# A change to a kernel

A Trainium2 kernel in Tile for eight cores. Each change is traced through the code before it is run; then its result is given, and at the end why.

## The inputs

From the reference program:

~~~python
kernel_name = 'mk_hybrid_d1_jaxref_r4_0f58e4'
~~~

The reference program's inputs, by name, type and shape, before any split over the cores:

~~~text
L0_attn_a_x: bfloat16 [32, 512, 256]
L0_attn_a_ln1_g: bfloat16 [256]
L0_attn_a_ln1_b: bfloat16 [256]
L0_attn_a_w_qkv: bfloat16 [256, 768]
L0_attn_a_b_qkv: bfloat16 [768]
L0_attn_a_w_out: bfloat16 [256, 256]
L0_attn_a_b_out: bfloat16 [256]
L0_attn_a_ln2_g: bfloat16 [256]
L0_attn_a_ln2_b: bfloat16 [256]
L0_attn_a_w1: bfloat16 [256, 1024]
L0_attn_a_b1: bfloat16 [1024]
L0_attn_a_w2: bfloat16 [1024, 256]
L0_attn_a_b2: bfloat16 [256]
L0_attn_b_Wq: bfloat16 [256, 256]
L0_attn_b_bq: bfloat16 [256]
L0_attn_b_Wk: bfloat16 [256, 256]
L0_attn_b_bk: bfloat16 [256]
L0_attn_b_Wv: bfloat16 [256, 256]
L0_attn_b_bv: bfloat16 [256]
L0_attn_b_Wo: bfloat16 [256, 256]
L0_attn_b_bo: bfloat16 [256]
L0_ffn_expert_embeddings: bfloat16 [8, 256]
L0_ffn_first_linear: bfloat16 [8, 512, 256]
L0_ffn_second_linear: bfloat16 [8, 256, 512]
~~~

## The kernel

This version passes the check below. Parts that the changes do not touch are left out, as marked.

~~~python
import numpy as np
import ml_dtypes
from concourse import mybir
import concourse.bass as bass
from concourse.ap import dram_disjoint_views
BF = mybir.dt.bfloat16
F32 = mybir.dt.float32
U32 = mybir.dt.uint32
I32 = mybir.dt.int32
ACT = mybir.ActivationFunctionType
ALU = mybir.AluOpType
AX = mybir.AxisListType
EPS = 1e-5
G8 = [list(range(8))]
CAP = 2048.0
def input_shard_spec():
    return {}
def _consts():
    bf = ml_dtypes.bfloat16
    i = np.arange(128)
    ident = np.eye(128, dtype=np.float32).astype(bf)
    tri = (i[:, None] <= i[None, :]).astype(np.float32).astype(bf)
# ... lines 23 to 25 left out
    cmask = cm.reshape(128, 512).astype(bf)
# ... lines 27 to 39 left out
    hma = np.zeros((128, 8), np.float32)
# ... lines 41 to 48 left out
    def g(r, k):
        return 8 * k + (r if k % 2 == 0 else 7 - r)
    gm = np.zeros((8, 48), np.float32)
    for c in range(8):
        for r in range(8):
            for k in range(2):
                for k2 in range(2):
                    gm[c, k * 16 + r * 2 + k2] = 1.0 if g(r, k2) < g(c, k) else 0.0
            gm[c, 32 + r] = 1.0 if g(r, 2) < g(c, 2) else 0.0
            gm[c, 40 + r] = 1.0 if g(r, 3) < g(c, 3) else 0.0
    return dict(ident=ident, tri=tri, cmask=cmask, alibi=alibi, gm=gm,
                small=np.concatenate([hma, hmb, qcb], 1))
def bc(ap, n, axis):
    v = ap.unsqueeze(axis)
    shp = list(v.shape)
    shp[axis] = n
    return v.broadcast_to(shp)
def kernel(tc, ins, outs):
    nc = tc.nc
    out = outs[0]
    I = {k[3:]: v[tuple(slice(None) for _ in v.shape)] for k, v in ins.items()}
    C = _consts()
    D = {k: nc.inline_tensor(v, "cst_" + k) for k, v in C.items()}
# ... lines 72 to 74 left out
    with es:
        wp = es.enter_context(tc.sbuf_pool(name="wp", bufs=1))
        t1 = es.enter_context(tc.sbuf_pool(name="t1", bufs=1))
        t2 = es.enter_context(tc.sbuf_pool(name="t2", bufs=2))
        t4 = es.enter_context(tc.sbuf_pool(name="t4", bufs=4))
        mo = es.enter_context(tc.sbuf_pool(name="mo", bufs=2))
        t3 = es.enter_context(tc.sbuf_pool(name="t3", bufs=3))
        mo4 = es.enter_context(tc.sbuf_pool(name="mo4", bufs=4))
        pmm = es.enter_context(tc.psum_pool(name="pmm", bufs=2))
        psc = es.enter_context(tc.psum_pool(name="psc", bufs=2))
        pac = es.enter_context(tc.psum_pool(name="pac", bufs=1))
        ppo = es.enter_context(tc.psum_pool(name="ppo", bufs=1))
        def mmt(shape, dt=F32):
            return pmm.tile(shape, dt, name="mm", tag="mm")
        def sct():
            return psc.tile([128, 2, 512], F32, name="sc", tag="sc")
        def act_(shape, dt=F32):
            return pac.tile(shape, dt, name="ac", tag="ac")
        def pot(shape, dt=F32):
            return ppo.tile(shape, dt, name="po", tag="po")
        xin = wp.tile([128, 16, 256], BF, name="xin")
        engs = [nc.sync, nc.scalar]
        def xload(k):
            off = (pid + 8 * k) if k % 2 == 0 else (8 * k + 7 - pid)
            nc.sync.dma_start(out=xin[:, 4 * k:4 * k + 4, :],
                              in_=I["attn_a_x"][bass.ds(off, 1), :, :].rearrange("a (t p) c -> p (a t) c", p=128))
        def load(name, shape, src, eng=nc.scalar, dt=BF):
            t = wp.tile(shape, dt, name=name)
            eng.dma_start(out=t[:], in_=src)
            return t
        xload(0)
        ident = load("ident", [128, 128], D["ident"][:, :])
        colsb = wp.tile([128, 32], BF, name="colsb")
        nc.vector.memset(colsb[:], 0.0)
        ncol = [0]
        def colload(src, n, eng=nc.scalar):
            c0 = ncol[0]
            ncol[0] += n
            eng.dma_start(out=colsb[:, c0:c0 + n], in_=src.rearrange("(k p) -> p k", p=128))
            return c0
        cols = wp.tile([128, 32], F32, name="cols")
        with nc.allow_non_contiguous_dma(reason="tiny bias columns"):
            c_g1 = colload(I["attn_a_ln1_g"], 2)
            c_b1 = colload(I["attn_a_ln1_b"], 2)
            c_qk = colload(I["attn_a_b_qkv"][0:512], 4)
            wqkv = load("wqkv", [128, 2, 768], I["attn_a_w_qkv"].rearrange("(k p) n -> p k n", p=128), eng=nc.sync)
            nc.vector.tensor_copy(cols[:, 0:8], colsb[:, 0:8])
            small = load("small", [128, 13], D["small"][:, :], dt=F32)
            cmask = load("cmask", [128, 512], D["cmask"][:, :])
            xload(1)
            c_g2 = colload(I["attn_a_ln2_g"], 2)
            c_b2 = colload(I["attn_a_ln2_b"], 2)
            c_f1 = colload(I["attn_a_b1"], 8)
            c_bq = ncol[0]
            c_bk = c_bq + 4
            for a in range(4):
                for (c0, nm) in ((c_bq, "attn_b_bq"), (c_bk, "attn_b_bk")):
                    nc.sync.dma_start(out=colsb[32 * a:32 * a + 16, c0:c0 + 4],
                                      in_=I[nm].rearrange("(g a d) -> a d g", g=4, a=4)[a])
            c_bv = c_bk + 4
            nc.sync.dma_start(out=colsb[:, c_bv:c_bv + 2], in_=I["attn_b_bv"].rearrange("(k p) -> p k", p=128))
            nc.vector.tensor_copy(cols[:, 8:32], colsb[:, 8:32])
        hma, hmb, qcb = small[:, 0:8], small[:, 8:12], small[:, 12:13]
        bva = wp.tile([128, 256], BF, name="bva")
        nc.scalar.dma_start(out=bva[:], in_=bc(I["attn_a_b_qkv"][512:768], 128, 0))
        brow = wp.tile([1, 3, 256], BF, name="brow")
        nc.scalar.dma_start(out=brow[:, 0, :], in_=bc(I["attn_a_b_out"], 1, 0))
        nc.scalar.dma_start(out=brow[:, 1, :], in_=bc(I["attn_a_b2"], 1, 0))
        nc.scalar.dma_start(out=brow[:, 2, :], in_=bc(I["attn_b_bo"], 1, 0))
        ones = wp.tile([128, 128], BF, name="ones")
        nc.vector.memset(ones[:], 1.0)
        wo_a = wp.tile([128, 2, 256], BF, name="wo_a")
        for par in range(2):
            nc.scalar.dma_start(out=wo_a[:, par, :],
                                in_=I["attn_a_w_out"].rearrange("(hp r d) c -> r hp d c", r=2, d=16)[par])
        w1 = load("w1", [128, 2, 1024], I["attn_a_w1"].rearrange("(k p) n -> p k n", p=128))
        w2 = load("w2", [128, 8, 256], I["attn_a_w2"].rearrange("(k p) n -> p k n", p=128))
        tri = load("tri", [128, 128], D["tri"][:, :])
        embn = load("embn", [8, 256], I["ffn_expert_embeddings"][:, :])
        gmt = wp.tile([128, 48], F32, name="gmt")
        nc.sync.dma_start(out=gmt[:], in_=D["gm"][bass.ds(pid, 1), :].broadcast_to([128, 48]))
        xload(2)
        xload(3)
        negh = wp.tile([128, 4], F32, name="negh")
        nc.vector.memset(negh[:], -0.5)
        econ = wp.tile([128, 4], F32, name="econ")
        nc.vector.memset(econ[:], 2.718281828459045)
        iot = wp.tile([128, 8], F32, name="iot")
        nc.gpsimd.iota(iot[:], pattern=[[1, 8]], base=0, channel_multiplier=0, allow_small_or_imprecise_dtypes=True)
        X = wp.tile([128, 16, 256], F32, name="X")
        W1T = wp.tile([128, 8, 2, 512], BF, name="W1T")
        W2T = wp.tile([128, 8, 4, 256], BF, name="W2T")
        embT = wp.tile([128, 2, 8], BF, name="embT")
        wqk = wp.tile([128, 2, 2, 16, 32], BF, name="wqk")
        wv_b = wp.tile([128, 2, 256], BF, name="wv_b")
        wo_b = wp.tile([128, 2, 256], BF, name="wo_b")
        kadd = wp.tile([128, 4, 512], BF, name="kadd")
        qadd = wp.tile([128, 4], F32, name="qadd")
        SA, SB = 352, 160
        NA, NB = 8 * SA, 8 * SB
        xs = [[nc.dram_tensor("moe_xs%d%d" % (i, j), [n, 256], BF, kind="Internal") for j, n in enumerate((NA, NB))] for i in range(2)]
        ys = [[nc.dram_tensor("moe_ys%d%d" % (i, j), [n, 256], BF, kind="Internal") for j, n in enumerate((NA, NB))] for i in range(2)]
        hs = [[nc.dram_tensor("moe_hs%d%d" % (i, j), [512, 256], BF, kind="Internal") for j in range(4)] for i in range(2)]
        def late_consts():
            pe_ = mmt([128, 2, 8], BF)
            for kc in range(2):
                nc.tensor.transpose(pe_[:, kc, :], embn[:, kc * 128:(kc + 1) * 128], ident[0:8, 0:8])
            nc.vector.tensor_copy(embT[:], pe_[:])
            zt = wp.tile([128, 256], BF, name="zt")
            nc.gpsimd.memset(zt[:], 0.0)
            for i in range(2):
                for j, n in enumerate((NA, NB)):
                    nc.sync.dma_start(out=xs[i][j].rearrange("(p j) c -> p j c", p=128), in_=bc(zt[:], n // 128, 1))
            yield
        def b_consts():
            nc.sync.dma_start(out=wv_b[:], in_=I["attn_b_Wv"].rearrange("(k p) n -> p k n", p=128))
            nc.sync.dma_start(out=wo_b[:], in_=I["attn_b_Wo"].rearrange("(k p) n -> p k n", p=128))
            nc.sync.dma_start(out=kadd[:], in_=D["alibi"][:, :, :])
            nc.gpsimd.memset(wqk[:], 0.0)
            for i, nm in enumerate(("Wq", "Wk")):
                ws = t2.tile([128, 2, 256], BF, name="ws", tag="yt")
                nc.sync.dma_start(out=ws[:], in_=I["attn_b_" + nm].rearrange("(k p) n -> p k n", p=128))
                for kc in range(2):
                    nc.gpsimd.tensor_copy(wqk[:, i, kc, :, 0:16], ws[:, kc, :].rearrange("p (h d) -> p h d", d=16))
                yield
            for g in range(4):
                nc.gpsimd.tensor_scalar(kadd[:, g, :], kadd[:, g, :], cols[:, c_bk + g:c_bk + g + 1], None, op0=ALU.add)
                yield
            nc.vector.tensor_scalar(qadd[:], cols[:, c_bq:c_bq + 4], qcb, None, op0=ALU.add)
            pb = act_([1, 256])
            for kc in range(2):
                nc.tensor.matmul(pb[:], colsb[:, c_bv + kc:c_bv + kc + 1], wo_b[:, kc, :], start=kc == 0, stop=False)
            nc.tensor.matmul(pb[:], ones[0:1, 0:1], brow[:, 2, :], start=False, stop=True)
            bvr = wp.tile([1, 2, 256], BF, name="bvr")
            nc.vector.tensor_copy(bvr[:, 0, :], pb[:])
            nc.vector.tensor_tensor(bvr[:, 1, :], pb[:], bvr[:, 0, :], op=ALU.subtract)
            B3.append(bvr)
            yield
        B3 = []
        def prep_expert(e):
            s1 = t2.tile([128, 4, 256], BF, name="s1", tag="xg")
            nc.sync.dma_start(out=s1[:], in_=I["ffn_first_linear"][e].rearrange("(c p) h -> p c h", p=128))
            s2 = t2.tile([128, 2, 512], BF, name="s2", tag="yt")
            nc.sync.dma_start(out=s2[:], in_=I["ffn_second_linear"][e].rearrange("(c p) i -> p c i", p=128))
            p1 = mmt([128, 2, 512], BF)
            for hc in range(2):
                for ic in range(4):
                    nc.tensor.transpose(p1[:, hc, ic * 128:(ic + 1) * 128], s1[:, ic, hc * 128:(hc + 1) * 128], ident[:])
            nc.scalar.copy(W1T[:, e], p1[:])
            yield
            p2 = mmt([128, 4, 256], BF)
            for hc in range(2):
                for ic in range(4):
                    nc.tensor.transpose(p2[:, ic, hc * 128:(hc + 1) * 128], s2[:, hc, ic * 128:(ic + 1) * 128], ident[:])
            nc.vector.tensor_copy(W2T[:, e], p2[:])
            yield
        def weave(main, n_main, fillers):
            total = sum(n for _, n in fillers)
            chain = (s for gen, _ in fillers for s in gen)
            done = 0
            for i, _ in enumerate(main):
                want = total * (i + 1) // n_main
                while done < want:
                    if next(chain, "end") == "end":
                        break
                    done += 1
            for _ in chain:
                pass
        def run(*gens):
            for gen in gens:
                for _ in gen:
                    pass
        def stats(src4, tag):
            st = t2.tile([128, 4, 6], F32, name="st" + tag)
            mv = mo4.tile([128, 4, 2], F32, name="mv" + tag)
            for t in range(4):
                nc.vector.bn_stats(st[:, t, :], src4[:, t, :])
                nc.vector.bn_aggr(mv[:, t, :], st[:, t, :])
            return mv
        def rsq(var, tag):
            a = t2.tile([128, 4], F32, name="rs_" + tag)
            nc.vector.tensor_scalar(a[:], var, EPS, None, op0=ALU.add)
            r = mo4.tile([128, 4], F32, name="rr_" + tag)
            nc.gpsimd.tensor_tensor(r[:], a[:], negh[:], op=ALU.pow)
            return r
        def norm(src4, m, r, tag):
            h = t2.tile([128, 4, 256], BF, name="h" + tag)
            for t in range(4):
                nc.vector.tensor_scalar(h[:, t, :], src4[:, t, :], m[:, t:t + 1], r[:, t:t + 1],
                                        op0=ALU.subtract, op1=ALU.mult)
            return h
        def transT(src):
            pt = mmt([128, 2, 512], BF)
            for kc in range(2):
                for t in range(4):
                    nc.tensor.transpose(pt[:, kc, t * 128:(t + 1) * 128], src[:, t, kc * 128:(kc + 1) * 128], ident[:])
            return pt
        def scaled_T(h, gcol, bcol, tag):
            hT = t2.tile([128, 2, 512], BF, name=tag)
            pt = transT(h)
            nc.vector.tensor_scalar(hT[:, 0, :], pt[:, 0, :], cols[:, gcol:gcol + 1], cols[:, bcol:bcol + 1],
                                    op0=ALU.mult, op1=ALU.add)
            nc.scalar.activation(hT[:, 1, :], pt[:, 1, :], ACT.Identity, bias=cols[:, bcol + 1:bcol + 2],
                                 scale=cols[:, gcol + 1:gcol + 2])
            return hT
        class St:
            pass
        L1 = [St() for _ in range(4)]
        L3 = [St() for _ in range(4)]
        def qb_half(s, hf):
            QB = t2.tile([128, 2, 4, 8, 64], BF, name="QB", tag="QB")
            for g in range(2):
                for h in range(8):
                    nc.vector.tensor_scalar(QB[:, g, :, h, :], s.qt[:, g, hf * 256:hf * 256 + 256].rearrange("p (b q) -> p b q", q=64),
                                            hma[:, h:h + 1], None, op0=ALU.mult)
            s.QB.append(QB)
        def front1(k):
            s = L1[k]
            x4 = xin[:, 4 * k:4 * k + 4, :]
            s.mv = mv = stats(x4, "a")
            s.r1 = r1 = rsq(mv[:, :, 1], "a")
            yield
            v2 = t2.tile([128, 4], F32, name="v2")
            nc.vector.tensor_mul(v2[:], r1[:], r1[:])
            nc.vector.tensor_mul(v2[:], v2[:], mv[:, :, 1])
            r2 = rsq(v2[:], "b")
            rr = t2.tile([128, 4], F32, name="rr")
            nc.vector.tensor_mul(rr[:], r1[:], r2[:])
            h = norm(x4, mv[:, :, 0], rr, "a")
            yield
            hT = scaled_T(h, c_g1, c_b1, "hT")
            s.KT = KT = t2.tile([128, 2, 576], BF, name="KT")
            nc.gpsimd.memset(KT[:, :, 0:64], 0.0)
            s.qt = t2.tile([128, 2, 512], BF, name="qt1")
            s.QB = []
            yield
            for g in range(2):
                pq = mmt([128, 512])
                for kc in range(2):
                    nc.tensor.matmul(pq[:], wqkv[:, kc, g * 128:(g + 1) * 128], hT[:, kc, :], start=kc == 0, stop=kc == 1)
                nc.scalar.activation(s.qt[:, g, :], pq[:], ACT.Identity, bias=cols[:, c_qk + g:c_qk + g + 1])
                yield
                pk = mmt([128, 512])
                for kc in range(2):
                    nc.tensor.matmul(pk[:], wqkv[:, kc, 256 + g * 128:256 + (g + 1) * 128], hT[:, kc, :], start=kc == 0, stop=kc == 1)
                nc.scalar.activation(KT[:, g, 64:576], pk[:], ACT.Identity, bias=cols[:, c_qk + 2 + g:c_qk + 3 + g])
                yield
            s.VA = VA = t2.tile([128, 4, 8, 33], BF, name="VA")
            s.VS = VS = t2.tile([128, 4, 8, 33], BF, name="VS")
            nc.gpsimd.memset(VA[:, :, :, 16], 1.0)
            nc.gpsimd.memset(VS[0:64, 0], 0.0)
            nc.gpsimd.memset(VS[0:64, 0, :, 16], 1.0)
            for t in range(4):
                pv = act_([128, 256])
                for kc in range(2):
                    nc.tensor.matmul(pv[:], hT[:, kc, t * 128:(t + 1) * 128], wqkv[:, kc, 512:768], start=kc == 0, stop=kc == 1)
                pv4 = pv[:].rearrange("p (h r d) -> p r h d", r=2, d=16)
                bv4 = bva[:].rearrange("p (h r d) -> p r h d", r=2, d=16)
                nc.vector.tensor_tensor(VA[:, t, :, 0:16], pv4[:, 0], bv4[:, 0], op=ALU.add)
                nc.vector.tensor_tensor(VA[:, t, :, 17:33], pv4[:, 1], bv4[:, 1], op=ALU.add)
                yield
            nc.sync.dma_start(out=VS[64:128, :], in_=VA[0:64, :])
            nc.sync.dma_start(out=VS[0:64, 1:4], in_=VA[64:128, 0:3])
            qb_half(s, 0)
            yield
        N_F1 = 12
        def main1(k):
            s = L1[k]
            s.R = R = t2.tile([128, 8, 8, 16], BF, name="Ra")
            for b in range(8):
                if b == 2:
                    qb_half(s, 1)
                QB = s.QB[b // 4]
                S = sct()
                for g in range(2):
                    nc.tensor.matmul(S[:, g, :], ident[:], cmask[:], start=True, stop=False)
                    nc.tensor.matmul(S[:, g, :], s.KT[:, g, b * 64:b * 64 + 128], QB[:, g, b % 4].rearrange("p h q -> p (h q)"),
                                     start=False, stop=True)
                Pt = t2.tile([128, 2, 512], BF, name="Pt", tag="P")
                nc.scalar.activation(Pt[:], S[:], ACT.Exp)
                po = pot([128, 8, 33]) if b % 2 == 0 else act_([128, 8, 33])
                V = s.VS[:, b // 2] if b % 2 == 0 else s.VA[:, b // 2]
                for hp in range(8):
                    nc.tensor.matmul(po[:, hp, :], Pt[:, hp // 4, (hp % 4) * 128:(hp % 4) * 128 + 128], V[:, hp, :], start=True, stop=True)
                rc = t2.tile([128, 8], F32, name="rca")
                nc.vector.reciprocal(rc[:], po[:, :, 16])
                nc.vector.tensor_tensor(R[0:64, b], po[0:64, :, 0:16], bc(rc[0:64], 16, 2), op=ALU.mult)
                nc.vector.tensor_tensor(R[64:128, b], po[64:128, :, 17:33], bc(rc[64:128], 16, 2), op=ALU.mult)
                yield
        def back1(k):
            s = L1[k]
            x4 = xin[:, 4 * k:4 * k + 4, :]
            X4 = X[:, 4 * k:4 * k + 4, :]
            xp = t1.tile([128, 4, 256], F32, name="xp")
            for t in range(4):
                nc.gpsimd.tensor_scalar(xp[:, t, :], x4[:, t, :], s.mv[:, t, 0:1], s.r1[:, t:t + 1],
                                        op0=ALU.subtract, op1=ALU.mult)
            pt = mmt([128, 8, 128], BF)
            for b in range(8):
                nc.tensor.transpose(pt[:, b, :], s.R[:, b].rearrange("p h d -> p (h d)"), ident[:])
            OT = t2.tile([128, 2, 512], BF, name="OT")
            nc.vector.tensor_copy(OT[:, 0, :].rearrange("p (b q) -> p b q", q=64), pt[:, :, 0:64])
            nc.scalar.copy(OT[:, 1, :].rearrange("p (b q) -> p b q", q=64), pt[:, :, 64:128])
            yield
            x2 = xp
            for t in range(4):
                pj = act_([128, 256])
                for par in range(2):
                    nc.tensor.matmul(pj[:], OT[:, par, t * 128:(t + 1) * 128], wo_a[:, par, :], start=par == 0, stop=False)
                nc.tensor.matmul(pj[:], ones[0:1, :], brow[:, 0, :], start=False, stop=True)
                nc.vector.tensor_tensor(x2[:, t, :], pj[:], xp[:, t, :], op=ALU.add)
                yield
            mv = stats(x2, "c")
            r = rsq(mv[:, :, 1], "c")
            h = norm(x2, mv[:, :, 0], r, "a")
            for t in range(4):
                nc.gpsimd.tensor_tensor(X4[:, t, :], x2[:, t, :], x4[:, t, :], op=ALU.add)
            yield
            h2T = scaled_T(h, c_g2, c_b2, "hT")
            yield
            G = [t3.tile([128, 4, 512], BF, name="G", tag="G") for _ in range(2)]
            for ic in range(8):
                pg = mmt([128, 512])
                for kc in range(2):
                    nc.tensor.matmul(pg[:], w1[:, kc, ic * 128:(ic + 1) * 128], h2T[:, kc, :], start=kc == 0, stop=kc == 1)
                nc.scalar.activation(G[ic // 4][:, ic % 4, :], pg[:], ACT.Gelu, bias=cols[:, c_f1 + ic:c_f1 + ic + 1])
            yield
            for t in range(4):
                pf = act_([128, 256])
                for ic in range(8):
                    nc.tensor.matmul(pf[:], G[ic // 4][:, ic % 4, t * 128:(t + 1) * 128], w2[:, ic, :], start=ic == 0, stop=False)
                nc.tensor.matmul(pf[:], ones[0:1, :], brow[:, 1, :], start=False, stop=True)
                nc.vector.tensor_tensor(X4[:, t, :], pf[:], X4[:, t, :], op=ALU.add)
                yield
        N_B1 = 12
        def front3(k):
            s = L3[k]
            X4 = X[:, 4 * k:4 * k + 4, :]
            mv = stats(X4, "a")
            r = rsq(mv[:, :, 1], "a")
            h = norm(X4, mv[:, :, 0], r, "a")
            yield
            hT = t2.tile([128, 2, 512], BF, name="hT")
            pt = transT(h)
            nc.scalar.copy(hT[:, 0, :], pt[:, 0, :])
            nc.vector.tensor_copy(hT[:, 1, :], pt[:, 1, :])
            yield
            s.QK = QK = t2.tile([128, 2, 4, 512], BF, name="QK", tag="QB")
            s.Vb = Vb = t2.tile([128, 4, 16, 17], BF, name="Vb", tag="VA")
            nc.gpsimd.memset(Vb[:, :, :, 16], 1.0)
            def qk(g):
                pq = mmt([128, 512])
                for kc in range(2):
                    nc.tensor.matmul(pq[:], wqk[:, 0, kc, 4 * g:4 * g + 4, :].rearrange("p h d -> p (h d)"), hT[:, kc, :], start=kc == 0, stop=kc == 1)
                nc.vector.tensor_scalar(QK[:, 0, g, :], pq[:], qadd[:, g:g + 1], None, op0=ALU.add)
                pk = mmt([128, 512])
                for kc in range(2):
                    nc.tensor.matmul(pk[:], wqk[:, 1, kc, 4 * g:4 * g + 4, :].rearrange("p h d -> p (h d)"), hT[:, kc, :], start=kc == 0, stop=kc == 1)
                nc.vector.tensor_tensor(QK[:, 1, g, :], pk[:], kadd[:, g, :], op=ALU.add)
            qk(0)
            yield
            for t in range(4):
                pv = act_([128, 256])
                for kc in range(2):
                    nc.tensor.matmul(pv[:], hT[:, kc, t * 128:(t + 1) * 128], wv_b[:, kc, :], start=kc == 0, stop=kc == 1)
                nc.vector.tensor_copy(Vb[:, t, :, 0:16], pv[:].rearrange("p (h d) -> p h d", d=16))
                yield
            for g in range(1, 4):
                qk(g)
                yield
        N_F3 = 10
        def mask3(s, g):
            QM = t3.tile([128, 4, 512], BF, name="QM", tag="G")
            for a in range(4):
                nc.vector.tensor_scalar(QM[:, a, :], s.QK[:, 0, g, :], hmb[:, a:a + 1], None, op0=ALU.mult)
            s.QM.append(QM)
        def main3(k):
            s = L3[k]
            s.Ob = Ob = t2.tile([128, 4, 256], BF, name="Ob", tag="VS")
            s.QM = []
            mask3(s, 0)
            for g in range(4):
                po = pot([128, 4, 4, 17])
                for a in range(4):
                    if a == 2 and g < 3:
                        mask3(s, g + 1)
                    QM = s.QM[g]
                    Pt = t2.tile([128, 4, 512], BF, name="Pb", tag="P")
                    for c in range(2):
                        S = sct()
                        for j in range(2):
                            kt = 2 * c + j
                            nc.tensor.matmul(S[:, j, :], s.QK[:, 1, g, kt * 128:(kt + 1) * 128], QM[:, a, :], start=True, stop=True)
                        nc.scalar.activation(Pt[:, 2 * c:2 * c + 2, :], S[:], ACT.Exp)
                    for q in range(4):
                        for kt in range(4):
                            nc.tensor.matmul(po[:, q, a, :], Pt[:, kt, q * 128:(q + 1) * 128], s.Vb[:, kt, 4 * g + a, :], start=kt == 0, stop=kt == 3)
                    yield
                rc = t2.tile([128, 4, 4], F32, name="rcb")
                nc.vector.reciprocal(rc[:], po[:, :, :, 16])
                for q in range(4):
                    nc.vector.tensor_tensor(Ob[:, q, 64 * g:64 * g + 64].rearrange("p (a d) -> p a d", d=16), po[:, q, :, 0:16],
                                            bc(rc[:, q, :], 16, 2), op=ALU.mult)
        def back3(k):
            s = L3[k]
            X4 = X[:, 4 * k:4 * k + 4, :]
            pt = transT(s.Ob)
            OT = t2.tile([128, 2, 512], BF, name="OT")
            nc.vector.tensor_copy(OT[:], pt[:])
            yield
            bvr = B3[0]
            for t in range(4):
                pj = act_([128, 256])
                for kc in range(2):
                    nc.tensor.matmul(pj[:], OT[:, kc, t * 128:(t + 1) * 128], wo_b[:, kc, :], start=kc == 0, stop=False)
                nc.tensor.matmul(pj[:], ones[0:1, :], bvr[:, 0, :], start=False, stop=False)
                nc.tensor.matmul(pj[:], ones[0:1, :], bvr[:, 1, :], start=False, stop=True)
                nc.vector.tensor_tensor(X4[:, t, :], pj[:], X4[:, t, :], op=ALU.add)
                yield
        N_B3 = 5
        class Moe:
            pass
        def moe_begin(mi):
            M = Moe()
            M.mi = mi
            M.cnt = mo.tile([128, 4, 8], F32, name="cnt")
            M.wk, M.cum, M.idx, M.oh, M.lpos = ([None] * 4 for _ in range(5))
            M.wsp = [None] * 4
            M.sc = [[], []]
            M.flb = mo.tile([128, 4], BF, name="flb")
            M.fli = mo.tile([128, 6], I32, name="fli")
            return M
        def route(M, k):
# ... lines 508 to 512 left out
            h = t2.tile([128, 4, 256], BF, name="hm")
            xn = t1.tile([128, 4, 256], F32, name="xn")
            lo = t1.tile([128, 4, 256], BF, name="lo")
# ... lines 516 to 521 left out
            hT = t1.tile([128, 2, 512], BF, name="hTm")
            loT = t1.tile([128, 2, 512], BF, name="loT")
# ... lines 524 to 533 left out
            lg = t2.tile([128, 4, 8], F32, name="lg")
            nc.vector.tensor_copy(lg[:], pl[:])
            yield
            m8 = t2.tile([128, 4, 8], F32, name="m8")
            ix = t2.tile([128, 4, 8], U32, name="ix")
# ... lines 539 to 541 left out
            ixf = t2.tile([128, 4, 2], F32, name="ixf")
            nc.vector.tensor_copy(ixf[:], ix[:, :, 0:2])
            dd = t2.tile([128, 4], F32, name="dd")
            nc.vector.tensor_sub(dd[:], m8[:, :, 1], m8[:, :, 0])
            ee = t2.tile([128, 4], F32, name="ee")
            nc.gpsimd.tensor_tensor(ee[:], econ[:], dd[:], op=ALU.pow)
            oh = mo4.tile([128, 2, 4, 8], F32, name="oh")
# ... lines 549 to 552 left out
            dn = t2.tile([128, 4], F32, name="dn")
            nc.vector.tensor_scalar(dn[:], ee[:], 1.0, None, op0=ALU.add)
            pr = t2.tile([128, 4, 2], F32, name="pr")
            nc.vector.reciprocal(pr[:, :, 0], dn[:])
            nc.vector.tensor_mul(pr[:, :, 1], pr[:, :, 0], ee[:])
            onp = t2.tile([128, 4, 2], F32, name="onp")
            nc.vector.tensor_scalar(onp[:], pr[:], 0.0, None, op0=ALU.is_gt)
            wk = mo4.tile([128, 4, 8], F32, name="wk")
            tmp = t2.tile([128, 4, 8], F32, name="tmpw")
# ... lines 562 to 564 left out
            on = t2.tile([128, 4, 8], BF, name="on")
# ... lines 566 to 574 left out
            cum = mo4.tile([128, 4, 8], F32, name="cum")
# ... lines 576 to 582 left out
        def slots(M, k, h, cum, oh, ixf, onp):
            S = SA if k < 2 else SB
            j = 0 if k < 2 else 1
            lc = mo4.tile([128, 4, 8], F32, name="lc")
# ... lines 587 to 591 left out
            pp = t2.tile([128, 2, 4, 8], F32, name="pp")
            nc.vector.tensor_tensor(pp[:], oh[:], bc(lc[:], 2, 1), op=ALU.mult)
            ps_ = t2.tile([128, 2, 4], F32, name="ps_")
            nc.vector.tensor_reduce(ps_[:], pp[:], axis=AX.X, op=ALU.add)
            inb = mo4.tile([128, 2, 4], F32, name="inb")
            nc.vector.tensor_scalar(inb[:], ps_[:], float(S), None, op0=ALU.is_le)
            nc.vector.tensor_tensor(inb[:], inb[:], onp[:].rearrange("p t s -> p s t"), op=ALU.mult)
            fi = t2.tile([128, 2, 4], F32, name="fi")
            nc.vector.scalar_tensor_tensor(fi[:], ixf[:].rearrange("p t s -> p s t"), float(S), ps_[:], op0=ALU.mult, op1=ALU.add)
            fs = t2.tile([128, 2, 4], F32, name="fs")
            nc.vector.tensor_scalar(fs[:], inb[:], -100000.0, 99999.0, op0=ALU.mult, op1=ALU.add)
            nc.vector.tensor_add(fs[:], fs[:], fi[:])
            si = t2.tile([128, 2, 4], U32, name="si")
# ... lines 605 to 607 left out
            gi = mo4.tile([128, 2, 4], U32, name="gi")
# ... lines 609 to 618 left out
        N_R = 10
        def gather_counts(M, src, n, name):
            ev = mo.tile([128, 8, n], F32, name=name)
            with tc.collective(replica_groups=G8, shared_outs=[ev[:]], sems=1) as cc:
                (recv,) = cc.sems
                inc = cc.remote_dma_broadcast_einops(ev[:], src, remote_sem=recv, repeat="R p f -> S p R f")
                cc.wait_inc(recv, inc, acquire=[ev[:]])
            return ev
        def live(M, k, ofs):
# ... lines 628 to 631 left out
            if k < 3:
                pp = t2.tile([128, 2, 4, 8], F32, name="pp")
                nc.vector.tensor_tensor(pp[:], M.oh[k][:], bc(wk[:], 2, 1), op=ALU.mult)
                wsp = mo4.tile([128, 2, 4], F32, name="wsp")
# ... lines 636 to 639 left out
                fl = t2.tile([128, 1], F32, name="fl")
                nc.vector.tensor_reduce(fl[:], wk[:].rearrange("p t e -> p (t e)"), axis=AX.X, op=ALU.max)
                nc.vector.tensor_scalar(M.flb[:, k:k + 1], fl[:], 0.0, None, op0=ALU.is_gt)
        def flags(M, k0, k1):
            pf = act_([128, 4])
            nc.tensor.matmul(pf[:, k0:k1], ones[:], M.flb[:, k0:k1], start=True, stop=True)
            nc.vector.tensor_copy(M.fli[:, k0:k1], pf[:, k0:k1])
            with nc.allow_low_precision(reason="integer counts"):
                nc.vector.tensor_reduce(M.fli[:, 4 + k0 // 2:5 + k0 // 2], pf[:, k0:k1], axis=AX.X, op=ALU.add)
        def exchange01(M):
            M.ev = ev = gather_counts(M, M.cnt[:, 0:2, :].rearrange("p k e -> p (k e)"), 16, "ev01")
            yield
            evv = ev[:].rearrange("p r (k e) -> p e (r k)", e=8)
            for k in range(2):
                of8 = t2.tile([128, 8, 16], F32, name="of8")
                nc.vector.tensor_tensor(of8[:], evv, bc(gmt[:, 16 * k:16 * k + 16], 8, 1), op=ALU.mult)
                ofs = t2.tile([128, 8], F32, name="ofs")
                nc.vector.tensor_reduce(ofs[:], of8[:], axis=AX.X, op=ALU.add)
                live(M, k, ofs[:])
                yield
            M.tot = mo.tile([128, 8], F32, name="tot")
            nc.vector.tensor_reduce(M.tot[:], evv, axis=AX.X, op=ALU.add)
            flags(M, 0, 2)
            yield
        def exchange2(M):
            ev = gather_counts(M, M.cnt[:, 2, :], 8, "ev2")
            yield
            evv = ev[:].rearrange("p r e -> p e r")
            of8 = t2.tile([128, 8, 8], F32, name="of8")
            nc.vector.tensor_tensor(of8[:], evv, bc(gmt[:, 32:40], 8, 1), op=ALU.mult)
            ofs = t2.tile([128, 8], F32, name="ofs")
            nc.vector.tensor_reduce(ofs[:], of8[:], axis=AX.X, op=ALU.add)
            nc.vector.tensor_add(ofs[:], ofs[:], M.tot[:])
            live(M, 2, ofs[:])
            s2 = t2.tile([128, 8], F32, name="s2t")
            nc.vector.tensor_reduce(s2[:], evv, axis=AX.X, op=ALU.add)
            nc.vector.tensor_add(M.tot[:], M.tot[:], s2[:])
            al = t2.tile([128, 1], F32, name="al")
            nc.vector.tensor_reduce(al[:], M.tot[:], axis=AX.X, op=ALU.min)
            nc.vector.tensor_scalar(M.flb[:, 3:4], al[:], CAP, None, op0=ALU.is_lt)
            flags(M, 2, 4)
            yield
        N_X1, N_X2 = 4, 2
        def expert(M, j, e):
            mi = M.mi
            S = (SA, SB)[j]
            nt, rem = S // 128, S % 128
            r0 = e * S
            xg = t2.tile([128, 3, 256], BF, name="xg", tag="xg")
# ... lines 689 to 695 left out
            xT = t2.tile([128, 2, S], BF, name="xT", tag="xT")
            nc.vector.tensor_copy(xT[:], pt[:])
            yield
            HT = t2.tile([128, 4, S], BF, name="HTs", tag="HT")
# ... lines 700 to 710 left out
            yt = t2.tile([128, 3, 256], BF, name="yt", tag="yt")
# ... lines 712 to 723 left out
        N_E = 6
        def experts(M, j, es_, busy_act=False):
            for e in es_:
                M.busy_act = busy_act
                for _ in expert(M, j, e):
                    yield
                    M.busy_act = busy_act
        def dense(M, k):
            X4 = X[:, 4 * k:4 * k + 4, :]
            h = t2.tile([128, 4, 256], BF, name="hm")
            nc.sync.dma_start(out=h[:], in_=hs[M.mi][k].rearrange("(t p) c -> p t c", p=128))
            hT = t1.tile([128, 2, 512], BF, name="hTm")
            pt = transT(h)
            nc.vector.tensor_copy(hT[:], pt[:])
            with tc.For_i(0, 8) as e:
                HT = t3.tile([128, 4, 512], BF, name="HTr", tag="G")
# ... lines 740 to 744 left out
                for t in range(4):
# ... lines 746 to 748 left out
                    wcol = t2.tile([128, 1], F32, name="wcol")
                    nc.vector.tensor_copy(wcol[:], M.wk[k][:, t, bass.ds(e, 1)])
                    nc.vector.scalar_tensor_tensor(X4[:, t, :], py[:], wcol[:], X4[:, t, :], op0=ALU.mult, op1=ALU.add)
        def flag(M, c):
            return nc.values_load(M.fli[0:1, c:c + 1], min_val=0, max_val=256, skip_runtime_bounds_check_because="sum of at most two counts of at most 128")
        def rare01(M):
            with tc.If(flag(M, 4) > 0):
                for k in range(2):
                    with tc.If(flag(M, k) > 0):
                        dense(M, k)
        def rare23(M):
            with tc.If(flag(M, 5) > 0):
                with tc.If(flag(M, 2) > 0):
                    dense(M, 2)
                with tc.If(flag(M, 3) > 0):
                    run(route(M, 3))
                    ev = gather_counts(M, M.cnt[:, 3, :], 8, "ev2")
                    of8 = t2.tile([128, 8, 8], F32, name="of8")
                    nc.vector.tensor_tensor(of8[:], ev[:].rearrange("p r e -> p e r"), bc(gmt[:, 40:48], 8, 1), op=ALU.mult)
                    ofs = t2.tile([128, 8], F32, name="ofs")
                    nc.vector.tensor_reduce(ofs[:], of8[:], axis=AX.X, op=ALU.add)
                    nc.vector.tensor_add(ofs[:], ofs[:], M.tot[:])
                    live(M, 3, ofs[:])
                    dense(M, 3)
        def combine(M, k):
            gi = M.idx[k][0]
            j = 0 if k < 2 else 1
            for t in range(4):
                for s in range(2):
                    yg = mo4.tile([128, 256], BF, name="yg")
                    nc.gpsimd.indirect_dma_start(yg[:], None, ys[M.mi][j][:, :], bass.IndirectOffsetOnAxis(ap=gi[:, s, t:t + 1], axis=0))
                    nc.vector.scalar_tensor_tensor(X[:, 4 * k + t, :], yg[:], M.wsp[k][:, s, t:t + 1], X[:, 4 * k + t, :], op0=ALU.mult, op1=ALU.add)
                    yield
        N_C = 8
        def output(k):
            for hf in range(2):
                yo = t2.tile([128, 512], BF, name="yo")
                nc.vector.tensor_copy(yo[:], X[:, 4 * k + 2 * hf:4 * k + 2 * hf + 2, :].rearrange("p t c -> p (t c)"))
                ya = t2.tile([128, 8, 512], BF, name="ya", tag="QB")
                with tc.collective(replica_groups=G8, shared_outs=[ya[:]], sems=1) as cc:
                    (recv,) = cc.sems
                    inc = cc.remote_dma_broadcast_einops(ya[:], yo[:], remote_sem=recv, repeat="R p f -> S p R f")
                    cc.wait_inc(recv, inc, acquire=[ya[:]])
                for r in range(8):
                    g = 8 * k + (r if k % 2 == 0 else 7 - r)
                    engs[r % 2].dma_start(out=out[g, 256 * hf:256 * hf + 256, :].rearrange("(t p) c -> p t c", p=128),
                                          in_=ya[:, r, :].rearrange("p (t c) -> p t c", c=256))
        M = moe_begin(0)
        M2 = moe_begin(1)
        run(front1(0))
        weave(main1(0), 8, [(front1(1), N_F1), (late_consts(), 1)] + [(prep_expert(e), 2) for e in range(4)])
        weave(main1(1), 8, [(back1(0), N_B1), (front1(2), N_F1), (route(M, 0), N_R), (prep_expert(4), 2)])
        weave(main1(2), 8, [(back1(1), N_B1), (front1(3), N_F1), (route(M, 1), N_R)] + [(prep_expert(e), 2) for e in range(5, 8)])
        weave(main1(3), 8, [(back1(2), N_B1), (exchange01(M), N_X1), (b_consts(), 8), (experts(M, 0, range(0, 5)), 5 * N_E)])
        weave(experts(M, 0, range(5, 8)), 3 * N_E, [(back1(3), N_B1), (route(M, 2), N_R)])
        rare01(M)
        run(combine(M, 0), front3(0))
        weave(main3(0), 16, [(exchange2(M), N_X2), (combine(M, 1), N_C), (front3(1), N_F3), (experts(M, 1, range(8)), 8 * N_E)])
        rare23(M)
        weave(main3(1), 16, [(back3(0), N_B3), (combine(M, 2), N_C), (route(M2, 0), N_R), (front3(2), N_F3)])
        weave(main3(2), 16, [(back3(1), N_B3), (route(M2, 1), N_R), (front3(3), N_F3), (exchange01(M2), N_X1), (experts(M2, 0, range(2), True), 2 * N_E)])
        weave(main3(3), 16, [(back3(2), N_B3), (route(M2, 2), N_R), (exchange2(M2), N_X2), (experts(M2, 0, range(2, 8), True), 6 * N_E)])
        weave(back3(3), N_B3, [(experts(M2, 1, range(0, 4)), 4 * N_E)])
        rare01(M2)
        rare23(M2)
        run(combine(M2, 0))
        output(3)
        output(0)
        run(combine(M2, 1))
        output(1)
        run(experts(M2, 1, range(4, 8)))
        run(combine(M2, 2))
        output(2)
~~~

## The check

Each version is built for the chip and then run in the instruction-level simulator with its race detector on. The run must end, and the outputs must be finite and agree with the reference within bounds. A version can fail by a data race, a semaphore race, a deadlock, NaN or inf, wrong values, a read of memory that it has not written, or a refusal by the build. The simulator fills memory that was never written with NaN and refuses most reads of bytes that still belong to an earlier tile. Tile gives a tile its slot at its first write; tiles of one tag take their slots in the order in which the code first writes them, while other ready work may be reordered; a deadlock over slots is found when the kernel is built.

## Change 1, to the kernel above

~~~diff
--- before.py
+++ after.py
@@ -98,12 +98,12 @@
             off = (pid + 8 * k) if k % 2 == 0 else (8 * k + 7 - pid)
             nc.sync.dma_start(out=xin[:, 4 * k:4 * k + 4, :],
                               in_=I["attn_a_x"][bass.ds(off, 1), :, :].rearrange("a (t p) c -> p (a t) c", p=128))
-        def load(name, shape, src, eng=nc.scalar, dt=BF):
+        def load(name, shape, src, eng=nc.sync, dt=BF):
             t = wp.tile(shape, dt, name=name)
             eng.dma_start(out=t[:], in_=src)
             return t
         xload(0)
-        ident = load("ident", [128, 128], D["ident"][:, :])
+        ident = load("ident", [128, 128], D["ident"][:, :], eng=nc.scalar)
         colsb = wp.tile([128, 32], BF, name="colsb")
         nc.vector.memset(colsb[:], 0.0)
         ncol = [0]
@@ -119,12 +119,14 @@
             c_qk = colload(I["attn_a_b_qkv"][0:512], 4)
             wqkv = load("wqkv", [128, 2, 768], I["attn_a_w_qkv"].rearrange("(k p) n -> p k n", p=128), eng=nc.sync)
             nc.vector.tensor_copy(cols[:, 0:8], colsb[:, 0:8])
-            small = load("small", [128, 13], D["small"][:, :], dt=F32)
-            cmask = load("cmask", [128, 512], D["cmask"][:, :])
+            small = load("small", [128, 13], D["small"][:, :], dt=F32, eng=nc.scalar)
+            cmask = load("cmask", [128, 512], D["cmask"][:, :], eng=nc.scalar)
             xload(1)
-            c_g2 = colload(I["attn_a_ln2_g"], 2)
-            c_b2 = colload(I["attn_a_ln2_b"], 2)
-            c_f1 = colload(I["attn_a_b1"], 8)
+            xload(2)
+            xload(3)
+            c_g2 = colload(I["attn_a_ln2_g"], 2, nc.sync)
+            c_b2 = colload(I["attn_a_ln2_b"], 2, nc.sync)
+            c_f1 = colload(I["attn_a_b1"], 8, nc.sync)
             c_bq = ncol[0]
             c_bk = c_bq + 4
             for a in range(4):
@@ -134,18 +136,20 @@
             c_bv = c_bk + 4
             nc.sync.dma_start(out=colsb[:, c_bv:c_bv + 2], in_=I["attn_b_bv"].rearrange("(k p) -> p k", p=128))
             nc.vector.tensor_copy(cols[:, 8:32], colsb[:, 8:32])
+        hmq = wp.tile([128, 8, 64], BF, name="hmq")
+        nc.vector.tensor_copy(hmq[:], bc(small[:, 0:8], 64, 2))
         hma, hmb, qcb = small[:, 0:8], small[:, 8:12], small[:, 12:13]
         bva = wp.tile([128, 256], BF, name="bva")
-        nc.scalar.dma_start(out=bva[:], in_=bc(I["attn_a_b_qkv"][512:768], 128, 0))
+        nc.sync.dma_start(out=bva[:], in_=bc(I["attn_a_b_qkv"][512:768], 128, 0))
         brow = wp.tile([1, 3, 256], BF, name="brow")
-        nc.scalar.dma_start(out=brow[:, 0, :], in_=bc(I["attn_a_b_out"], 1, 0))
-        nc.scalar.dma_start(out=brow[:, 1, :], in_=bc(I["attn_a_b2"], 1, 0))
-        nc.scalar.dma_start(out=brow[:, 2, :], in_=bc(I["attn_b_bo"], 1, 0))
+        nc.sync.dma_start(out=brow[:, 0, :], in_=bc(I["attn_a_b_out"], 1, 0))
+        nc.sync.dma_start(out=brow[:, 1, :], in_=bc(I["attn_a_b2"], 1, 0))
+        nc.sync.dma_start(out=brow[:, 2, :], in_=bc(I["attn_b_bo"], 1, 0))
         ones = wp.tile([128, 128], BF, name="ones")
         nc.vector.memset(ones[:], 1.0)
         wo_a = wp.tile([128, 2, 256], BF, name="wo_a")
         for par in range(2):
-            nc.scalar.dma_start(out=wo_a[:, par, :],
+            nc.sync.dma_start(out=wo_a[:, par, :],
                                 in_=I["attn_a_w_out"].rearrange("(hp r d) c -> r hp d c", r=2, d=16)[par])
         w1 = load("w1", [128, 2, 1024], I["attn_a_w1"].rearrange("(k p) n -> p k n", p=128))
         w2 = load("w2", [128, 8, 256], I["attn_a_w2"].rearrange("(k p) n -> p k n", p=128))
@@ -153,8 +157,6 @@
         embn = load("embn", [8, 256], I["ffn_expert_embeddings"][:, :])
         gmt = wp.tile([128, 48], F32, name="gmt")
         nc.sync.dma_start(out=gmt[:], in_=D["gm"][bass.ds(pid, 1), :].broadcast_to([128, 48]))
-        xload(2)
-        xload(3)
         negh = wp.tile([128, 4], F32, name="negh")
         nc.vector.memset(negh[:], -0.5)
         econ = wp.tile([128, 4], F32, name="econ")
@@ -228,18 +230,19 @@
                     nc.tensor.transpose(p2[:, ic, hc * 128:(hc + 1) * 128], s2[:, hc, ic * 128:(ic + 1) * 128], ident[:])
             nc.vector.tensor_copy(W2T[:, e], p2[:])
             yield
-        def weave(main, n_main, fillers):
-            total = sum(n for _, n in fillers)
-            chain = (s for gen, _ in fillers for s in gen)
-            done = 0
+        def weave(main, n_main, *chains):
+            state = [[sum(n for _, n in c), 0, (x for gen, _ in c for x in gen)] for c in chains]
             for i, _ in enumerate(main):
-                want = total * (i + 1) // n_main
-                while done < want:
-                    if next(chain, "end") == "end":
-                        break
-                    done += 1
-            for _ in chain:
-                pass
+                for st in state:
+                    want = st[0] * (i + 1) // n_main
+                    while st[1] < want:
+                        if next(st[2], "end") == "end":
+                            st[1] = st[0]
+                            break
+                        st[1] += 1
+            alive = [st[2] for st in state]
+            while alive:
+                alive = [c for c in alive if next(c, "end") != "end"]
         def run(*gens):
             for gen in gens:
                 for _ in gen:
@@ -284,23 +287,27 @@
         def qb_half(s, hf):
             QB = t2.tile([128, 2, 4, 8, 64], BF, name="QB", tag="QB")
             for g in range(2):
-                for h in range(8):
-                    nc.vector.tensor_scalar(QB[:, g, :, h, :], s.qt[:, g, hf * 256:hf * 256 + 256].rearrange("p (b q) -> p b q", q=64),
-                                            hma[:, h:h + 1], None, op0=ALU.mult)
+                q4 = s.qt[:, g, hf * 256:hf * 256 + 256].rearrange("p (b q) -> p b q", q=64)
+                nc.vector.tensor_tensor(QB[:, g], bc(q4, 8, 2), hmq[:].unsqueeze(1).broadcast_to([128, 4, 8, 64]), op=ALU.mult)
             s.QB.append(QB)
-        def front1(k):
+        def pre1(k):
             s = L1[k]
             x4 = xin[:, 4 * k:4 * k + 4, :]
-            s.mv = mv = stats(x4, "a")
-            s.r1 = r1 = rsq(mv[:, :, 1], "a")
-            yield
+            s.mv = mv = stats(x4, "a1")
+            s.r1 = r1 = rsq(mv[:, :, 1], "a1")
             v2 = t2.tile([128, 4], F32, name="v2")
             nc.vector.tensor_mul(v2[:], r1[:], r1[:])
             nc.vector.tensor_mul(v2[:], v2[:], mv[:, :, 1])
             r2 = rsq(v2[:], "b")
-            rr = t2.tile([128, 4], F32, name="rr")
-            nc.vector.tensor_mul(rr[:], r1[:], r2[:])
-            h = norm(x4, mv[:, :, 0], rr, "a")
+            s.rr = mo4.tile([128, 4], F32, name="rr")
+            nc.vector.tensor_mul(s.rr[:], r1[:], r2[:])
+            s.nmr = mo4.tile([128, 4], F32, name="nmr")
+            nc.vector.scalar_tensor_tensor(s.nmr[:], mv[:, :, 0], -1.0, r1[:], op0=ALU.mult, op1=ALU.mult)
+            yield
+        def front1(k):
+            s = L1[k]
+            x4 = xin[:, 4 * k:4 * k + 4, :]
+            h = norm(x4, s.mv[:, :, 0], s.rr, "a")
             yield
             hT = scaled_T(h, c_g1, c_b1, "hT")
             s.KT = KT = t2.tile([128, 2, 576], BF, name="KT")
@@ -337,7 +344,7 @@
             nc.sync.dma_start(out=VS[0:64, 1:4], in_=VA[64:128, 0:3])
             qb_half(s, 0)
             yield
-        N_F1 = 12
+        N_F1 = 11
         def main1(k):
             s = L1[k]
             s.R = R = t2.tile([128, 8, 8, 16], BF, name="Ra")
@@ -352,7 +359,7 @@
                                      start=False, stop=True)
                 Pt = t2.tile([128, 2, 512], BF, name="Pt", tag="P")
                 nc.scalar.activation(Pt[:], S[:], ACT.Exp)
-                po = pot([128, 8, 33]) if b % 2 == 0 else act_([128, 8, 33])
+                po = pot([128, 8, 33])
                 V = s.VS[:, b // 2] if b % 2 == 0 else s.VA[:, b // 2]
                 for hp in range(8):
                     nc.tensor.matmul(po[:, hp, :], Pt[:, hp // 4, (hp % 4) * 128:(hp % 4) * 128 + 128], V[:, hp, :], start=True, stop=True)
@@ -365,10 +372,6 @@
             s = L1[k]
             x4 = xin[:, 4 * k:4 * k + 4, :]
             X4 = X[:, 4 * k:4 * k + 4, :]
-            xp = t1.tile([128, 4, 256], F32, name="xp")
-            for t in range(4):
-                nc.gpsimd.tensor_scalar(xp[:, t, :], x4[:, t, :], s.mv[:, t, 0:1], s.r1[:, t:t + 1],
-                                        op0=ALU.subtract, op1=ALU.mult)
             pt = mmt([128, 8, 128], BF)
             for b in range(8):
                 nc.tensor.transpose(pt[:, b, :], s.R[:, b].rearrange("p h d -> p (h d)"), ident[:])
@@ -376,19 +379,19 @@
             nc.vector.tensor_copy(OT[:, 0, :].rearrange("p (b q) -> p b q", q=64), pt[:, :, 0:64])
             nc.scalar.copy(OT[:, 1, :].rearrange("p (b q) -> p b q", q=64), pt[:, :, 64:128])
             yield
-            x2 = xp
+            x2 = t1.tile([128, 4, 256], F32, name="x2")
             for t in range(4):
                 pj = act_([128, 256])
                 for par in range(2):
                     nc.tensor.matmul(pj[:], OT[:, par, t * 128:(t + 1) * 128], wo_a[:, par, :], start=par == 0, stop=False)
                 nc.tensor.matmul(pj[:], ones[0:1, :], brow[:, 0, :], start=False, stop=True)
-                nc.vector.tensor_tensor(x2[:, t, :], pj[:], xp[:, t, :], op=ALU.add)
+                nc.vector.scalar_tensor_tensor(x2[:, t, :], x4[:, t, :], s.r1[:, t:t + 1], pj[:], op0=ALU.mult, op1=ALU.add)
                 yield
             mv = stats(x2, "c")
             r = rsq(mv[:, :, 1], "c")
             h = norm(x2, mv[:, :, 0], r, "a")
             for t in range(4):
-                nc.gpsimd.tensor_tensor(X4[:, t, :], x2[:, t, :], x4[:, t, :], op=ALU.add)
+                nc.vector.scalar_tensor_tensor(X4[:, t, :], x2[:, t, :], s.nmr[:, t:t + 1], x4[:, t, :], op0=ALU.add, op1=ALU.add)
             yield
             h2T = scaled_T(h, c_g2, c_b2, "hT")
             yield
@@ -795,27 +798,26 @@
                                           in_=ya[:, r, :].rearrange("p (t c) -> p t c", c=256))
         M = moe_begin(0)
         M2 = moe_begin(1)
-        run(front1(0))
-        weave(main1(0), 8, [(front1(1), N_F1), (late_consts(), 1)] + [(prep_expert(e), 2) for e in range(4)])
-        weave(main1(1), 8, [(back1(0), N_B1), (front1(2), N_F1), (route(M, 0), N_R), (prep_expert(4), 2)])
-        weave(main1(2), 8, [(back1(1), N_B1), (front1(3), N_F1), (route(M, 1), N_R)] + [(prep_expert(e), 2) for e in range(5, 8)])
-        weave(main1(3), 8, [(back1(2), N_B1), (exchange01(M), N_X1), (b_consts(), 8), (experts(M, 0, range(0, 5)), 5 * N_E)])
-        weave(experts(M, 0, range(5, 8)), 3 * N_E, [(back1(3), N_B1), (route(M, 2), N_R)])
+        run(pre1(0), front1(0))
+        weave(main1(0), 8, [(pre1(1), 1), (front1(1), N_F1)], [(pre1(2), 1), (pre1(3), 1), (late_consts(), 1)] + [(prep_expert(e), 2) for e in range(4)])
+        weave(main1(1), 8, [(back1(0), N_B1), (route(M, 0), N_R)], [(front1(2), N_F1), (prep_expert(4), 2), (prep_expert(5), 2)])
+        weave(main1(2), 8, [(back1(1), N_B1), (route(M, 1), N_R)], [(front1(3), N_F1), (prep_expert(6), 2), (prep_expert(7), 2)])
+        weave(main1(3), 8, [(experts(M, 0, range(8)), 8 * N_E)], [(exchange01(M), N_X1), (b_consts(), 8)])
         rare01(M)
-        run(combine(M, 0), front3(0))
-        weave(main3(0), 16, [(exchange2(M), N_X2), (combine(M, 1), N_C), (front3(1), N_F3), (experts(M, 1, range(8)), 8 * N_E)])
+        weave((x for gen in (back1(2), back1(3)) for x in gen), 2 * N_B1, [(combine(M, 0), N_C)])
+        weave(route(M, 2), N_R, [(front3(0), N_F3)])
+        weave(main3(0), 16, [(exchange2(M), N_X2), (experts(M, 1, range(8)), 8 * N_E)], [(combine(M, 1), N_C), (front3(1), N_F3)])
         rare23(M)
-        weave(main3(1), 16, [(back3(0), N_B3), (combine(M, 2), N_C), (route(M2, 0), N_R), (front3(2), N_F3)])
-        weave(main3(2), 16, [(back3(1), N_B3), (route(M2, 1), N_R), (front3(3), N_F3), (exchange01(M2), N_X1), (experts(M2, 0, range(2), True), 2 * N_E)])
-        weave(main3(3), 16, [(back3(2), N_B3), (route(M2, 2), N_R), (exchange2(M2), N_X2), (experts(M2, 0, range(2, 8), True), 6 * N_E)])
-        weave(back3(3), N_B3, [(experts(M2, 1, range(0, 4)), 4 * N_E)])
+        weave(main3(1), 16, [(back3(0), N_B3), (route(M2, 0), N_R)], [(combine(M, 2), N_C), (front3(2), N_F3)])
+        weave(main3(2), 16, [(back3(1), N_B3), (route(M2, 1), N_R), (exchange01(M2), N_X1)], [(front3(3), N_F3)])
+        weave(main3(3), 16, [(back3(2), N_B3), (route(M2, 2), N_R), (exchange2(M2), N_X2)], [(experts(M2, 0, range(8), True), 8 * N_E)])
         rare01(M2)
+        weave(back3(3), N_B3, [(experts(M2, 1, range(0, 2)), 2 * N_E)], [(combine(M2, 0), N_C)])
         rare23(M2)
-        run(combine(M2, 0))
         output(3)
         output(0)
+        run(experts(M2, 1, range(2, 8)))
         run(combine(M2, 1))
         output(1)
-        run(experts(M2, 1, range(4, 8)))
         run(combine(M2, 2))
         output(2)
~~~

### Trace

1. Hunks in order.
 - `load` defaults to `nc.sync`; `ident`, `small`, `cmask` stay on scalar. Column, bias and weight loads move to sync; `xload(2)`, `xload(3)` move earlier.
 - New `hmq` [128,8,64] BF in `wp`.
 - `weave` takes several chains and drains them round-robin.
 - `qb_half`: 16 `tensor_scalar` become two `tensor_tensor`.
 - `pre1` split from `front1`; new tags `sta1`, `mva1`, `rs_a1`, `rr_a1`, `nmr`; `rr` moves from `t2` to `mo4`; `N_F1` = 11.
 - `main1` always takes `pot`; `act_` is dropped there.
 - `back1`: `xp` is replaced by `x2`, with two `scalar_tensor_tensor` forms.
 - The schedule of weaves, `rare01` and outputs is reordered.

2. Loads. Does any reader precede its load? `cols[:, 8:32]` is copied after the `c_g2`, `c_b2`, `c_f1`, `attn_b_*` loads, still in that order in code. The column numbers do not move: 0, 2, 4, then 8, 10, 12, `c_bq` = 20, `c_bk` = 24, `c_bv` = 28, ending at 30 of 32. The queue change alone orders nothing: the Trainium skill (DMA page) says completion is not FIFO per issuing engine. The order comes from Tile's tracking of each tile's writes and reads, which covers any engine. `xin` chunks 2 and 3 are written before `pre1(2)` reads them.

3. `hmq`. It is written from `small[:, 0:8]` after `small` is loaded, broadcast to [128,8,64]. `hma`'s fill is left out; the name and its use suggest a per-head mask with a scale, 1/4 for d=16, exact in bf16. That is not printed; in any case bf16 rounding is of the same size as that of the bf16 `QB`.

4. `qb_half` shapes. `q4` is [128,4,64]; `bc(q4, 8, 2)` gives [128,4,8,64] with strides (64,0,1). `hmq[:].unsqueeze(1)` broadcast gives [128,4,8,64] with strides (0,64,1). `QB[:, g]` is [128,4,8,64], same index order (b,h,q) as the old `QB[:, g, :, h, :]`. That is three free dims per operand, and the Trainium skill (DVE operands page) gives `s3s3d3_tt` three 3-D patterns. Legal, all in SBUF.

5. `pre1`/`front1` values. r1, v2, r2 and `rr` keep their formulas. `nmr` = -mean·r1. `mva1`, `rr_a1`, `rr`, `nmr` each have four writers (k=0..3) and four slots, so none is reused before `back1(3)`. `sta1`, `rs_a1`, `v2` close within a step. `front1` yields: norm 1, scaled_T 1, g loop 4, t loop 4, last 1 = 11, agreeing with `N_F1`.

6. `back1` values. `x2` = x·r1 + pj, against the old (x−m)·r1 + pj. The row difference is the constant m·r1, which `bn_aggr` and `norm` remove. Does the residual get it back? `X4 = (x2 + nmr) + x4` restores −m·r1. Correct. Operands: `x4` SBUF, `pj` PSUM, so only one PSUM tensor; the column scalar does not count. The second form is all SBUF on vector. The removed gpsimd block filled only `xp`, and no other printed line names it.

7. PSUM. Does `pot` with one slot lock up? For b=0 PE writes `po`, vector reads `po[:, :, 16]` and both halves; b=1 needs that slot and waits for those three reads, none of which needs b=1. The chain runs to b=7 likewise. In `act_`, printed users (`front1` and `front3` pv, `back1` pj and pf, `back3` pj, `flags`, `pb`) write and read within one step, so two chains cannot hold it crosswise. Route and expert PSUM lines are left out.

8. Weave. A finished chain sets `st[1] = st[0]`; b_consts yields 7 against 8 (chain 11 against 12), which only ends early. Every chain is then drained. The generator expressions bind `c` at once.

9. `QB` slots (2). Order: Q(0,0), Q(0,1), Q(1,0), Q(1,1), Q(2,0), and so on. In main1(0), chain one has 12 steps: 12·7//8 = 10 after b=6, 12 after b=7, so Q(1,0) comes after Q(0,0)'s last read at b=3. In main1(1), chain B has 15: 15·5//8 = 9, 15·6//8 = 11, so Q(2,0) comes after b=5; Q(1,0) is last read at b=3. Closed. `QK` tiles follow one per k: QK(2) is made in main3(1), and QK(0) was last read in main3(0).

10. `Ra` slots (2), the place most exposed since `back1(2)` moved past main1(3). Ra(2) needs Ra(0), read in `back1(0)` step one during main1(1). Ra(3) needs Ra(1), read in `back1(1)` during main1(2). Ra(2) and Ra(3) then stay open together until `back1(2)` and `back1(3)`: exactly two. Closed.

11. `hT`, `ha`, `G`. In main1(1), `hT` of front1(2) is open from trip 1 to trip 5 and `h2T` of back1(0) opens at trip 2 (22·3//8 = 8): two open, two slots, and no third before both end. `ha` is open across one yield, one tile per chain. `G`: back1(2) and back1(3) run one after the other, so the first pair is read before the second is needed.

12. main1(3): 48 expert steps, six per trip, so chain A stands at an expert's last yield when b_consts writes `ws`, which is read in its own step. prep 4..7 finish by main1(2), before experts 4..7 need `W1T`, `W2T`.

13. Does `experts(M, 0)` need exchange01, now a parallel chain? Its inputs are likely `xs`, `W1T` and `W2T`; `live` gives `wk`, `wsp` and flags, which `dense`, `combine` and `rare01`/`rare23` read. Expert's body is partly left out, so this rests on the printed lines. `combine(M, 0)` follows both.

14. X order. X0: rare01(M), combine(M,0), then front3(0). X1: combine(M,1), then front3(1) in the same chain. X2: back1(2), route(M,2), rare23(M), combine(M,2), front3(2). X3: back1(3), rare23(M), front3(3), back3(3), rare23(M2), output(3). At the end X0 gets rare01(M2) and combine(M2,0) before `output(0)`; combine(M2,1) reads `ys[1][0]`, finished in main3(3); combine(M2,2) follows experts 2..7 of j=1. Each is in order.

15. `gi`, `wsp`, `oh`, `wk` (4 slots). wsp(M2,1) is the fifth; wsp(M,0) was last read by combine(M,0) before main3. gi(M2,1) likewise follows combine(M,1). Closed.

16. Space. `hmq` adds 1024 bytes; small tags add 192+64+128+128+64+128 = 704. The printed tiles come to about 206 KB before the change, so about 208,200 bytes against about 212,800. It fits with near 4.6 KB, though tiles in left-out lines cannot be counted.

17. Weighing. No fault was found. The riskiest new access is Ra(3)'s first write in main1(3) with Ra(2) still unread; `back1(1)` in main1(2)'s chain frees the slot it needs. Residual doubt lies in hidden route and expert lines and in space. The forecast is that the version passes.

Verdict before the run: it passes the check (chance of passing: 85 in 100).

### Result

The version passed the check.

## Why change 1 passed

A near version deadlocked:

~~~text
concourse.bass_interp.DeadlockException: Deadlock detected!
Tile Vb_4933 (needed by I-4934, InstMemset from kernel.py::427) is waiting for a slot of tag 'VA' of pool 't2' (bufs=2); all of that tag's slots are held by Vb_3085, Vb_3888.
Tile ac_2726 (needed by I-2727, InstMatmult from kernel.py::386) is waiting for a slot of tag 'ac' (without tag= or offset=, a tile's tag is its name) of pool 'pac' (bufs=1); all of that tag's slots are held by ac_2721.
Tile x2_2720 (needed by I-2725, InstTensorScalarPtr from kernel.py::388) is waiting for a slot of tag 'x2' (without tag= or offset=, a tile's tag is its name) of pool 't1' (bufs=1); all of that tag's slots are held by x2_2709.
[cut]
~~~

From that version to this one:

~~~diff
--- before.py
+++ after.py
@@ -805,11 +805,11 @@
         weave(main1(3), 8, [(experts(M, 0, range(8)), 8 * N_E)], [(exchange01(M), N_X1), (b_consts(), 8)])
         rare01(M)
-        weave(back1(2), N_B1, [(combine(M, 0), N_C)], [(back1(3), N_B1)])
+        weave((x for gen in (back1(2), back1(3)) for x in gen), 2 * N_B1, [(combine(M, 0), N_C)])
         weave(route(M, 2), N_R, [(front3(0), N_F3)])
         weave(main3(0), 16, [(exchange2(M), N_X2), (experts(M, 1, range(8)), 8 * N_E)], [(combine(M, 1), N_C), (front3(1), N_F3)])
         rare23(M)
         weave(main3(1), 16, [(back3(0), N_B3), (route(M2, 0), N_R)], [(combine(M, 2), N_C), (front3(2), N_F3)])
-        weave(main3(2), 16, [(back3(1), N_B3), (route(M2, 1), N_R), (exchange01(M2), N_X1)], [(front3(3), N_F3), (experts(M2, 0, range(2), True), 2 * N_E)])
-        weave(main3(3), 16, [(back3(2), N_B3), (route(M2, 2), N_R), (exchange2(M2), N_X2)], [(experts(M2, 0, range(2, 8), True), 6 * N_E)])
+        weave(main3(2), 16, [(back3(1), N_B3), (route(M2, 1), N_R), (exchange01(M2), N_X1)], [(front3(3), N_F3)])
+        weave(main3(3), 16, [(back3(2), N_B3), (route(M2, 2), N_R), (exchange2(M2), N_X2)], [(experts(M2, 0, range(8), True), 8 * N_E)])
         rare01(M2)
         weave(back3(3), N_B3, [(experts(M2, 1, range(0, 2)), 2 * N_E)], [(combine(M2, 0), N_C)])
~~~

The easiest place to break is the pair `back1(2)` and `back1(3)`, now put side by side. Each makes `x2 = t1.tile(...)`, and `t1` has `bufs=1`; each also takes `pj = act_([128, 256])` from `pac`, also `bufs=1`. `x2` lives from its first `scalar_tensor_tensor` write until `stats`, `norm` and the `X4` adds have read it, across four yields. The line that keeps this right is `for gen in (back1(2), back1(3)) for x in gen`: the first generator ends before the second makes a tile.

The near version wove them as main and chain, one step each per trip. By the order of ids, x2_2709 and ac_2726 are `back1(2)`'s `x2` and second `pj`, and x2_2720 and ac_2721 are `back1(3)`'s `x2` and first `pj`. I-2725 would read ac_2721 but waits for the slot of x2_2709. That slot frees only after later `back1(2)` steps, whose I-2727 waits for ac_2721's slot. That is a cycle. The Vb_4933 line is likely a consequence.

The order rule (a tag's tiles are first written in code order) comes from the check's text, and the holders from the message; a slot frees only after its tile's last access. The build stopped there, so nothing of the near version reached a chip. The `experts(M2, 0, ...)` move is not shown to matter; alone it is not run.

The trace in hindsight. The forecast was right, but no step checked the slot of `x2`. Step 11 came nearest with "back1(2) and back1(3) run one after the other", applied to `G` alone. Step 7 is false: "write and read within one step, so two chains cannot hold it crosswise". `pj`'s read also writes `x2`, which can wait on another chain's tile; the near version's ac and x2 lines show exactly that hold. Step 17 named `Ra` instead. Step 15 heads `oh` and `wk` but traces neither. Steps 12 and 13 lean on the left-out body of `expert`. Step 16 holds: a recount gives about 208,400 bytes of printed tiles. The pass settles space, the legality of the new operands, and the hidden route and expert doubts, for this check only.

To carry over. When a reschedule lets two instances of one generator interleave, check every one-slot tag that lives across a yield together with each one-slot PSUM tile whose reader writes it; reading a tile in its own step does not free it if that reader waits for another slot.
